# A change to a kernel

A Trainium2 kernel in raw Bass. Each change is traced through the code before it is run; then its result is given, and at the end why.

## The inputs

From the reference program:

~~~python
kernel_name = 'mk_vit_tower_d1_tok_img1024_r4_007efb'
~~~

The reference program's inputs, by name, type and shape:

~~~text
x: float32 [64, 3, 96, 96]
L0_tok_W: float32 [256, 768]
L0_tok_b: float32 [256]
L0_attn_g1: float32 [256]
L0_attn_b1: float32 [256]
L0_attn_Wa: float32 [256, 256]
L0_attn_ba: float32 [256]
L0_attn_Wb: float32 [256, 256]
L0_attn_bb: float32 [256]
L0_attn_Wc: float32 [256, 256]
L0_attn_bc: float32 [256]
L0_attn_g2: float32 [256]
L0_attn_b2: float32 [256]
L0_attn_W1: float32 [256, 1024]
L0_attn_bm1: float32 [1024]
L0_attn_W2: float32 [1024, 256]
L0_attn_bm2: float32 [256]
L0_ffn_w_q: float32 [256, 2048]
L0_ffn_bn_gamma: float32 [2048]
L0_ffn_bn_beta: float32 [2048]
L0_ffn_keys: float32 [8, 64, 2, 128]
L0_ffn_down_embed: float32 [4096, 256]
L0_ffn_up_embed: float32 [4096, 256]
~~~

## The kernel

This version passes the check below. Parts that the changes do not touch are left out, as marked.

~~~python
from contextlib import ExitStack
import numpy as np
import concourse.bass as bass
from concourse import mybir
ALU = mybir.AluOpType
ACT = mybir.ActivationFunctionType
AX_X = mybir.AxisListType.X
F32 = mybir.dt.float32
F16 = mybir.dt.float16
U32 = mybir.dt.uint32
P = 128
IMAGES, SEQ, DIM, PATCH = 64, 36, 256, 768
TOKENS = IMAGES * SEQ
TILES = TOKENS // P
HALVES = 2
BT = 3
BLK = BT * P
BPH = TILES // HALVES // BT
HT = BT * BPH
DC = DIM // P
KC = PATCH // P
HID = 1024
HC = HID // P
HEADS, NKEYS, TOPK = 8, 64, 8
PH = 2 * HEADS
QC = PH * P
PICKS = HEADS * TOPK
EA, EB = 128, 32
GB = 2
GT = GB * P
NBLK = TOKENS // GT
TURN_FIRST, TURN_AT = 11, 5
UP_FIRST = EB - 4
BQ = EB // 2
PAIRS = P // 2
PCH = PAIRS // 2
W_SCALE = 2.0 ** 15
EPS = 1e-5
STEPS = [("Y", 0), ("Y", 1), ("tG", 0), ("Y", 2), ("tG", 1), ("G", 0), ("tG", 2), ("G", 1), ("C", 0),
         ("G", 2), ("tM", 0), ("C", 1), ("Ma", 0), ("tM", 1), ("C", 2), ("Mb", 0), ("Ma", 1), ("tM", 2),
         ("Mb", 1), ("tF", 0), ("Ma", 2), ("S", 0), ("R", 0), ("Mb", 2), ("tF", 1), ("R", 1), ("tF", 2),
         ("R", 2)]
ROW_STEPS = [("Y", 0), ("Y", 1), ("Y", 2), ("G", 0), ("C", 0), ("G", 1), ("C", 1), ("G", 2), ("C", 2),
             ("M", 0), ("M", 1), ("M", 2)]
def numbered(*kinds):
    order = [s for s in STEPS if s[0] in kinds]
    return {s: n for n, s in enumerate(order)}, len(order)
ROW_USE, ROW_USES = numbered("Y", "Mb", "S")
COL_USE, COL_USES = numbered("tG", "tM", "tF", "C")
COLS_USE, COLS_USES = numbered("tG", "tM")
FREE_USE, FREES = numbered("tF", "C")
OUT_USE = {}
_n = 0
for _s in STEPS:
    if _s[0] in ("G", "Ma"):
        OUT_USE[_s] = _n
        _n += 3 * DC if _s[0] == "G" else HC
OUT_USES = _n
OB = 3
LOOP_CHAIN = 42
TOPK_LINKS, HOT_LINKS = 12, 4
assert OUT_USES % OB == 0
def vit_tower_kernel(nc, t):
    ctx = ExitStack()
    with ctx:
        def sem(name):
            return ctx.enter_context(nc.semaphore(name))
        def sb(name, shape, dt=F32):
            return ctx.enter_context(nc.sbuf_tensor(name, shape, dt))
        ps = ctx.enter_context(nc.psum_tensor("ps", [P, 8, 512], F32))
        down_w = sb("down_w", [P, DC, EB, EA])
        ident = sb("ident", [P, P])
        row_exp = sb("row_exp", [P, PICKS])
        neg_half = sb("neg_half", [P, PH])
        ARENA = 38144
        arena = sb("arena", [P, ARENA])
        at = [0]
        def carve(*shape, dt=F32):
            n = int(np.prod(shape)) // (2 if dt == F16 else 1)
            v = arena[:, at[0]:at[0] + n]
            at[0] += n
            assert at[0] <= ARENA, at[0]
            if dt != F32:
                v = v.bitcast(dt)
            if len(shape) == 2:
                v = v.rearrange("p (a b) -> p a b", a=shape[0])
            elif len(shape) == 3:
                v = v.rearrange("p (a b c) -> p a b c", a=shape[0], b=shape[1])
            elif len(shape) == 4:
                v = v.rearrange("p (a b c d) -> p a b c d", a=shape[0], b=shape[1], c=shape[2])
            return v
# ... lines 92 to 101 left out
        resid = carve(BPH, BT, DIM)
# ... lines 103 to 107 left out
        feat = carve(BPH, DC, BLK)
# ... lines 109 to 122 left out
        at[0] = 0
        up_w = carve(EB, DIM)
        iota_a = carve(EA, PCH, dt=F16)
        assert at[0] <= acts_at
        at[0] = acts_at
        acts = carve(2, EB, GT)
        hot_a = carve(2, EA, PCH, dt=F16)
        hot_b_hi = carve(2, 2 * EB, PCH, dt=F16)
        hot_b_lo = carve(2, 2 * EB, PCH, dt=F16)
        sims = carve(PH * NKEYS)
        pair_sums = carve(HEADS, TOPK * TOPK)
        out_row = carve(2, DIM)
        res_row = carve(2, DIM)
        picked = sims[:, :].rearrange("p (n j) -> p n j", j=TOPK)
        feat2 = sb("feat2", [P, 2, DC, GT])
        w_sim = sb("w_sim", [P, DC, PH * NKEYS])
# ... lines 139 to 150 left out
        mean_c = sb("mean_c", [P, DC])
# ... lines 152 to 155 left out
        q_scale = sb("q_scale", [P, PH])
        q_shift = sb("q_shift", [P, PH])
        q_tmp = sb("q_tmp", [P, PH])
        iota8 = sb("iota8", [P, TOPK])
        spare = sb("spare", [P, 1])
        zero_w = sb("zero_w", [P, P])
        iota_row = sb("iota_row", [P, EA], F16)
# ... lines 163 to 178 left out
        def row_slot(j):
            return ps[:, j // 2, (j % 2) * DIM:(j % 2) * DIM + DIM]
        def back_slot(j):
            return ps[:, 2 + j // 2, (j % 2) * DIM:(j % 2) * DIM + DIM]
        def col_slot(c):
            return ps[:, 2 + c, 0:BLK]
        def out_slot(n):
            return ps[:, 4 + n % OB, 0:BLK]
        moments = ps[:, 7, :]
        folded = ps[:, 2:6, :].rearrange("p a b -> p (a b)")
# ... lines 189 to 192 left out
        s_bar = sem("barrier_tables_in")
        s_tab = sem("down_table_in")
        s_up = sem("up_table_in")
        s_first_patch = [sem(f"first_patches_in{j}") for j in range(BT)]
        s_gatew = sem("gate_weights_in")
        s_mlpw = sem("mlp_weights_in")
        s_qw = sem("query_weights_in")
# ... lines 200 to 218 left out
        s_first = sem("first_column_ready")
# ... lines 220 to 226 left out
        s_bact = sem("barrier_act")
        s_qvf = sem("query_moment_free")
        s_f2 = [sem("features2_in0"), sem("features2_in1")]
        s_res = [sem("resid_in0"), sem("resid_in1")]
        s_sim = sem("sims_ready")
        s_simf = sem("sims_free")
        s_d = sem("down_ready")
        s_a = sem("acts_ready")
# ... lines 235 to 245 left out
        s_st = [sem("stored0"), sem("stored1")]
        block = ctx.enter_context(nc.Block())
        @block.sync
        def _(sp):
# ... lines 250 to 255 left out
            sp.dma_start(w_mlp1, t["w_mlp1"]).then_inc(s_mlpw, 16)
            sp.dma_start(w_mlp2, t["w_mlp2"]).then_inc(s_mlpw, 16)
            sp.dma_start(w_q, t["w_q"]).then_inc(s_qw, 16)
            sp.dma_start(down_w[:, :, :, :], t["down"]).then_inc(s_tab, 16)
            for k in range(BPH):
                sp.wait_ge(s_row, BT * (ROW_USE["Y", k] + 1))
                if k == 0:
# ... lines 263 to 282 left out
            for k in range(BPH):
                sp.wait_ge(s_sp2[k], 16 * (HALVES + 1))
                sp.wait_ge(s_sp1[k], 16 * (HALVES + 1))
            for r in range(2):
                sp.dma_start(res_row[:, r], t["resid"][:, r, :]).then_inc(s_res[r], 16)
            def block2(i, par, last):
                for r in range(2):
                    T = 2 * i + r
                    sp.wait_ge(s_of, T + 3)
                    sp.dma_start(t["out"][:, bass.ds(T, 1) if not isinstance(T, int) else slice(T, T + 1), :],
                                 out_row[:, r:r + 1, :]).then_inc(s_st[r], 16)
                    if not last:
                        sp.dma_start(res_row[:, r:r + 1, :],
                                     t["resid"][:, bass.ds(T + 2, 1) if not isinstance(T, int) else slice(T + 2, T + 3), :]) \
                            .then_inc(s_res[r], 16)
            def load2(i, par):
                sp.wait_ge(s_d, 16 * (i - 1))
                off = i * GT
                sp.dma_start(feat2[:, par], t["feat"][:, :, bass.ds(off, GT) if not isinstance(i, int) else slice(off, off + GT)]) \
                    .then_inc(s_f2[par], 16)
            for i in range(2):
                sp.wait_ge(s_sim, GB * (i + 1))
# ... lines 305 to 311 left out
            for i in range(NBLK - 3, NBLK):
                block2(i, i % 2, i == NBLK - 1)
            for r in range(2):
                sp.wait_ge(s_st[r], 16 + 16 * NBLK)
        @block.gpsimd
        def _(pool):
            chain = [0]
            def link(ins):
                chain[0] += 1
                ins.then_inc(s_pool, 1)
                pool.wait_ge(s_pool, chain[0])
            link(pool.memset(ident[:, :], 0.0))
            pool.affine_select(out=ident[:, :], in_=ident[:, :], compare_op=ALU.not_equal, fill=1.0,
                               base=0, pattern=[[-1, P]], channel_multiplier=1).then_inc(s_const, 1)
            pool.memset(row_exp[:, :], float(np.exp(1.0))).then_inc(s_const, 1)
            pool.memset(neg_half[:, :], -0.5).then_inc(s_const, 1)
            pool.iota(iota8[:, :], pattern=[[1, TOPK]], base=0, channel_multiplier=0,
                      allow_small_or_imprecise_dtypes=True).then_inc(s_const, 1)
            pool.iota(iota_row[:, :], pattern=[[1, EA]], base=0, channel_multiplier=0,
                      allow_small_or_imprecise_dtypes=True).then_inc(s_const, 1)
            pool.wait_ge(s_const, 5)
            def rstd_step(n):
                pool.wait_ge(s_var, n)
                pool.tensor_tensor(rstd[:, :], var_eps[:, :], neg_half[:, 0:BT], ALU.pow).then_inc(s_rstd, 1)
            with pool.Fori(0, HALVES) as hf:
                nv = [0]
                per_v = 4 * BPH
                def rstd_next():
                    nv[0] += 1
                    rstd_step(hf * per_v + nv[0])
                def centre(k):
                    pool.wait_ge(s_xn, hf * BPH + k + 1)
                    if k == 0:
                        pool.wait_ge(s_rowf, (hf * ROW_USES + ROW_USE["S", 0] + 2) * BT)
                    pool.tensor_tensor(centred[:, k], normed[:, k],
                                       shift.unsqueeze(1).to_broadcast([P, BT, DIM]), ALU.subtract) \
                        .then_inc(s_cen, 1)
                for kind, k in ROW_STEPS:
                    if kind == "Y":
                        rstd_next()
                        rstd_next()
                    elif kind == "C":
                        rstd_next()
                        pool.wait_ge(s_h2, hf * BPH + k + 1)
                        a = resid[:, k]
                        pool.tensor_tensor(a, a, embed[:, k], ALU.add).then_inc(s_pool, 1)
                        pool.wait_ge(s_pool, hf * BPH + k + 1 + chain[0])
                        pool.tensor_tensor(a, a, mlp_bias.unsqueeze(1).to_broadcast([P, BT, DIM]), ALU.add) \
                            .then_inc(s_base, 1)
                    elif kind == "M":
                        if k == 2:
                            centre(0)
                            centre(1)
                        rstd_next()
                centre(2)
                assert nv[0] == per_v
            pool.wait_ge(s_b, 4)
            pool.tensor_tensor(q_scale[:, :], q_vare[:, :], neg_half[:, :], ALU.pow).then_inc(s_bpool, 1)
            def exps_step(T):
                pool.wait_ge(s_ex, T + 1)
                pool.tensor_tensor(exps[:, :], row_exp[:, :], exps_in[:, :], ALU.pow).then_inc(s_e, 1)
            with pool.Fori(0, TILES) as T:
                exps_step(T)
        @block.scalar
        def _(act):
            loads = [("tok_b", tok_bias), ("pos", pos_row), ("mlp_b2", mlp_bias)]
            for name, dst in loads:
                act.dma_start(dst, t[name].to_broadcast([P, DIM])).then_inc(s_bp, 16)
            for name, dst in [("col_par", col_par[:, :, :]), ("gate_b", gate_bias[:, :, :]),
                              ("mlp_b1", hid_bias[:, :]), ("bn_par", bn_par[:, :, :])]:
# ... lines 382 to 386 left out
            with act.Fori(0, HALVES) as hf:
                for kind, k in STEPS:
# ... lines 389 to 404 left out
                    elif kind == "Ma":
                        for n in range(HC):
                            act.wait_ge(s_out, hf * OUT_USES + OUT_USE[kind, k] + n + 1)
                            nc.scalar.activation(hidden[:, n, :], out_slot(OUT_USE[kind, k] + n), ACT.Gelu,
                                                 bias=hid_bias[:, n:n + 1]).then_inc(s_outf, 1)
                    elif kind == "tF":
                        act.wait_ge(s_col, hf * COL_USES + COL_USE[kind, k] + 1)
                        act.wait_ge(s_sp2[k], hf * 16 + 16)
                        for c in range(DC):
                            ins = nc.scalar.activation(feat[:, k, c, :], col_slot(c), ACT.Copy,
                                                       accum_out=sums[:, c, bass.ds(hf * BPH + k, 1)])
                        ins.then_inc(s_colf, 1)
                        if k == 0:
                            act.wait_ge(s_colf, hf * FREES + FREE_USE[kind, k] + 2)
                            nc.scalar.activation(first_col[:, bass.ds(hf, 1), :],
                                                 feat[:, 0, :, 0:1].rearrange("p c o -> p o c"),
                                                 ACT.Copy).then_inc(s_first, 1)
                    elif kind == "S":
                        act.wait_ge(s_row, (hf * ROW_USES + ROW_USE[kind, 0] + 1) * BT)
                        nc.scalar.activation(shift, row_slot(0), ACT.Copy).then_inc(s_rowf, BT)
            def copy_turned(T):
                act.wait_ge(s_v, T + 1)
                for m in range(2):
                    p0 = m * PAIRS
                    ins = nc.scalar.activation(
                        turned[p0:p0 + PAIRS, :, :],
                        ps[p0:p0 + PAIRS, 6, 0:3 * P].rearrange("p (c n) -> p c n", c=3)[:, :, p0:p0 + PAIRS],
                        ACT.Copy)
                ins.then_inc(s_tv, 1)
            def gelus(i, par, first, end):
                for q in range(first, end):
                    act.wait_ge(s_d, 16 * i + q + 1)
                    nc.scalar.activation(acts[:, par, 2 * q:2 * q + 2, :],
                                         ps[:, q % 2, :].rearrange("p (b n) -> p b n", b=2),
                                         ACT.Gelu_apprx_tanh).then_inc(s_a, 1)
            act.wait_ge(s_cen, HALVES * BPH)
            gelus(0, 0, 0, BQ)
            act.wait_ge(s_bpe, 2)
            nc.scalar.activation(w_sim[:, :, :].rearrange("p c n -> p (c n)"), folded, ACT.Copy).then_inc(s_bact, 1)
            for k in range(BPH):
                act.wait_ge(s_sp1[k], 16 * (HALVES + 1))
                act.wait_ge(s_sp2[k], 16 * (HALVES + 1))
            gelus(1, 1, 0, TURN_FIRST)
            copy_turned(0)
            gelus(1, 1, TURN_FIRST, BQ)
            copy_turned(1)
            gelus(2, 0, 0, TURN_AT)
            copy_turned(2)
            gelus(2, 0, TURN_AT, BQ // 2)
            def full_block(i, par, more):
                copy_turned(2 * i + 1)
                gelus(i + 1, 1 - par, BQ // 2, BQ // 2 + TURN_AT)
                copy_turned(2 * i + 2)
                gelus(i + 1, 1 - par, BQ // 2 + TURN_AT, BQ)
                if more:
                    gelus(i + 2, par, 0, BQ // 2)
            with act.Fori(1, NBLK - 2, 2) as i:
                for n in range(2):
                    full_block(i + n, 1 - n, True)
            full_block(NBLK - 2, 1, False)
            copy_turned(TILES - 1)
        @block.tensor
        def _(pe):
# ... lines 468 to 476 left out
                def cols_free(step):
                    order = [x for x in STEPS if x in COL_USE]
                    before = order[order.index(step) - 1]
                    if before in COLS_USE:
                        pe.wait_ge(s_colsb, hf * COLS_USES + COLS_USE[before] + 1)
                    elif step == order[0]:
                        pe.wait_ge(s_colf, hf * FREES + 1)
                    else:
                        pe.wait_ge(s_colf, hf * FREES + FREE_USE[before] + 2)
                def turn(src, kind, k, ready):
                    pe.wait_ge(ready, hf * BPH + k + 1)
                    cols_free((kind, k))
                    for c in range(DC):
                        for j in range(BT):
                            ins = nc.tensor.transpose(col_slot(c)[:, j * P:(j + 1) * P],
                                                      src[:, k, j, c * P:(c + 1) * P], ident[:, :])
                    ins.then_inc(s_col, 1)
                def rows_free(kind, k, j):
                    pe.wait_ge(s_rowf, (hf * ROW_USES + ROW_USE[kind, k]) * BT + max(j + 1, 2))
# ... lines 496 to 561 left out
            def down(i, par, first, end):
                for q in range(first, end):
                    pe.wait_ge(s_a, 16 * i + q + 1)
                    for b in range(2):
                        for c in range(DC):
                            ins = nc.tensor.matmul(ps[:, q % 2, b * GT:(b + 1) * GT], down_w[:, c, 2 * q + b, :],
                                                   feat2[:, par, c, :], start=(c == 0), stop=(c == DC - 1))
                    ins.then_inc(s_d, 1)
            pe.sem_inc(s_a, 2)
            pe.wait_ge(s_tab, 16)
            pe.wait_ge(s_rowf, (HALVES * ROW_USES + 1) * BT)
            pe.wait_ge(s_b, 2)
            for c in range(DC):
                ins = nc.tensor.matmul(back_slot(0)[:, c * P:(c + 1) * P], delta[:, c:c + 1].to_broadcast([P, P]),
                                       ident[:, :], start=True, stop=True)
            ins.then_inc(s_bpe, 1)
            pe.wait_ge(s_f2[0], 16)
            down(0, 0, 0, 4)
            pe.wait_ge(s_qw, 16)
            pe.wait_ge(s_b, 3)
            for h in range(PH):
# ... lines 583 to 585 left out
                    ins = nc.tensor.matmul(ps[:, 4 + h % OB, 0:DIM + 1], w_q[:, c, h * P:(h + 1) * P],
                                           cov[:, c, :], start=(c == 0), stop=(c == DC - 1))
                ins.then_inc(s_mom, 1)
            down(0, 0, 4, BQ)
            pe.wait_ge(s_b, 6)
            pe.wait_ge(s_bar, 32)
            for c in range(DC):
# ... lines 593 to 608 left out
            def sim(i, par, tiles):
                for r in tiles:
                    pe.wait_ge(s_simf, 2 * i + r + 1)
                    for n in range(2):
                        for c in range(DC):
                            ins = nc.tensor.matmul(ps[:, 4 + n, :], feat2[:, par, c, r * P:(r + 1) * P],
                                                   w_sim[:, c, n * 512:(n + 1) * 512],
                                                   start=(c == 0), stop=(c == DC - 1))
                    ins.then_inc(s_sim, 1)
            def turn_picks(i, r):
                pe.wait_ge(s_pk, 2 * i + r + 1)
                pe.wait_ge(s_vf, 2 * i + r + 1)
                for m in range(3):
                    ins = nc.tensor.transpose(ps[:, 6, m * P:(m + 1) * P],
                                              picks[:, r, m, :, :].rearrange("p a b -> p (a b)"), ident[:, :])
                ins.then_inc(s_v, 1)
            def spread(i, r, between=None):
                for ch in range(PAIRS // 8):
                    if ch % 4 == 0:
                        pe.wait_ge(s_oh, (2 * i + r) * 2 + ch // 4 + 1)
                    pe.wait_ge(s_gf, (2 * i + r) * 8 + ch + 1)
                    for p in range(8):
                        tt = (ch % 4) * 8 + p
                        o = ps[:, 2 + ch % 2, p * 2 * EB:(p + 1) * 2 * EB]
                        nc.tensor.matmul(o, hot_a[:, ch // 4, :, tt], hot_b_hi[:, ch // 4, :, tt],
                                         start=True, stop=False)
                        ins = nc.tensor.matmul(o, hot_a[:, ch // 4, :, tt], hot_b_lo[:, ch // 4, :, tt],
                                               start=False, stop=True)
                    ins.then_inc(s_g, 1)
                    if between and ch % 2:
                        up(*between, UP_FIRST + ch // 2, UP_FIRST + ch // 2 + 1)
            def up(i, par, r, first, end):
                if first == 0:
                    pe.wait_ge(s_gf, (2 * i + r) * 8 + 8 + 2)
                    pe.wait_ge(s_of, 2 * i + r + 2)
                for b in range(first, end):
                    ins = nc.tensor.matmul(ps[:, 7, r * DIM:(r + 1) * DIM], acts[:, par, b, r * P:(r + 1) * P],
                                           up_w[:, b, :], start=(b == 0), stop=(b == EB - 1))
                if end == EB:
                    ins.then_inc(s_o, 1)
            sim(0, 0, [0])
            pe.wait_ge(s_f2[1], 16)
            down(1, 1, 0, 1)
            sim(0, 0, [1])
            down(1, 1, 1, TURN_FIRST)
# ... lines 654 to 660 left out
            sim(1, 1, [0])
            up(0, 0, 1, 0, UP_FIRST)
            sim(1, 1, [1])
            pe.wait_ge(s_f2[0], 32)
            down(2, 0, 0, TURN_AT)
            turn_picks(1, 0)
            down(2, 0, TURN_AT, BQ // 2)
            def full_block(i, par, loads):
                other = 1 - par
                spread(i, 0, (i - 1, other, 1))
                turn_picks(i, 1)
                up(i, par, 0, 0, UP_FIRST)
                spread(i, 1, (i, par, 0))
                sim(i + 1, other, [0])
                up(i, par, 1, 0, UP_FIRST)
                sim(i + 1, other, [1])
                down(i + 1, other, BQ // 2, BQ // 2 + TURN_AT)
                turn_picks(i + 1, 0)
                down(i + 1, other, BQ // 2 + TURN_AT, BQ)
                if loads is not None:
                    pe.wait_ge(s_f2[par], loads)
                    down(i + 2, par, 0, BQ // 2)
            with pe.Fori(1, NBLK - 2, 2) as i:
                for n in range(2):
                    full_block(i + n, 1 - n, i * 8 + (24 if n == 0 else 40))
            full_block(NBLK - 2, 1, None)
            last = NBLK - 1
            spread(last, 0, (last - 1, 1, 1))
            turn_picks(last, 1)
# ... lines 690 to 693 left out
        def _(dve):
            V = nc.vector
            V.memset(zero_w[:, :], 0.0).then_inc(s_dve, 1)
            def take_wait():
                return V.memset(spare[:, :], 0.0)
            for k in range(BPH):
                dve.sem_inc(s_sp1[k], 16)
            for r in range(2):
                dve.sem_inc(s_st[r], 16)
            dve.wait_ge(s_bp, 48)
            V.tensor_tensor(tok_bias, tok_bias, pos_row, ALU.add).then_inc(s_b, 1)
            dve.wait_ge(s_b, 1)
            with dve.Fori(0, HALVES) as hf:
                n_chain = [0]
                n_var = [0]
                def link(ins):
                    n_chain[0] += 1
                    ins.then_inc(s_dve, 1)
                    dve.wait_ge(s_dve, hf * LOOP_CHAIN + 1 + n_chain[0])
                def norm(src, dst, done):
                    for j in range(BT):
                        ins = V.bn_stats(stats[:, j, :], src[:, j, :])
                    link(ins)
                    take_wait()
                    for j in range(BT):
                        ins = V.bn_aggr(mv[:, j, :], stats[:, j, :])
                    link(ins)
                    V.tensor_scalar(var_eps[:, :], mv[:, :, 1], EPS, None, ALU.add).then_inc(s_var, 1)
                    n_var[0] += 1
                    dve.wait_ge(s_rstd, hf * (4 * BPH) + n_var[0])
                    for j in range(BT):
                        ins = V.tensor_scalar(dst[:, j, :], src[:, j, :], mv[:, j, 0:1], rstd[:, j:j + 1],
                                              ALU.subtract, ALU.mult)
                    if done is None:
                        link(ins)
                    else:
                        ins.then_inc(done, 1)
                for kind, k in ROW_STEPS:
# ... lines 732 to 764 left out
                        dve.wait_ge(s_colf, hf * FREES + FREE_USE[kind, k] + 2)
                        norm(resid[:, k], normed[:, k], s_h2)
                    elif kind == "M":
                        dve.wait_ge(s_base, hf * BPH + k + 1)
                        for j in range(BT):
                            dve.wait_ge(s_row, (hf * ROW_USES + ROW_USE["Mb", k]) * BT + max(j + 1, 2))
                            V.tensor_tensor(embed[:, k, j, :], row_slot(j), resid[:, k, j, :], ALU.add) \
                                .then_inc(s_rowf, 1)
# ... lines 773 to 776 left out
            done = [1 + HALVES * LOOP_CHAIN]
            def link(ins):
                done[0] += 1
                ins.then_inc(s_dve, 1)
                dve.wait_ge(s_dve, done[0])
            dve.wait_ge(s_colf, HALVES * FREES + 1)
            link(V.tensor_reduce(mean_c[:, :], sums[:, :, :], AX_X, ALU.add))
            link(V.tensor_scalar(mean_c[:, :], mean_c[:, :], 1.0 / TOKENS, None, ALU.mult))
            V.tensor_tensor(delta[:, :], mean_c[:, :], first_col[:, 0, :], ALU.subtract).then_inc(s_b, 1)
            dve.wait_ge(s_b, 2)
            dve.wait_ge(s_bpe, 1)
            dve.wait_ge(s_mom, HALVES * BPH)
            for c in range(DC):
                ins = V.tensor_scalar(outer[:, c, :], back_slot(0), delta[:, c:c + 1], None, ALU.mult)
            link(ins)
            link(V.tensor_copy(cov[:, :, DIM], mean_c[:, :]))
            V.scalar_tensor_tensor(out=cov[:, :, 0:DIM], in0=moments.rearrange("p (c n) -> p c n", c=DC),
                                   scalar=1.0 / TOKENS, in1=outer, op0=ALU.mult, op1=ALU.subtract) \
                .then_inc(s_b, 1)
            dve.wait_ge(s_bar, 32)
            dve.wait_ge(s_par, 16 * 4)
            for h in range(PH):
                dve.wait_ge(s_mom, HALVES * BPH + h + 1)
                if h:
                    dve.wait_ge(s_qvf, h)
# ... lines 802 to 859 left out
            def experts(r, lk):
                key_x, key_y = keys_xy[:, 0, :], keys_xy[:, 1, :]
                lk(V.tensor_scalar(upper[:, :], key_y, float(EB), None, ALU.is_ge))
                V.scalar_tensor_tensor(out=picks[:, r, 0, :, :],
                                       in0=key_x.unsqueeze(1).to_broadcast([P, 2, PICKS]), scalar=2.0,
                                       in1=upper[:, :].unsqueeze(1).to_broadcast([P, 2, PICKS]),
                                       op0=ALU.mult, op1=ALU.add)
                lk(V.scalar_tensor_tensor(out=picks[:, r, 1, 0, :], in0=upper[:, :], scalar=-float(EB),
                                          in1=key_y, op0=ALU.mult, op1=ALU.add))
                V.tensor_scalar(picks[:, r, 1, 1, :], picks[:, r, 1, 0, :], float(EB), None, ALU.add)
            def weights(T, r, lk):
                dve.wait_ge(s_e, T + 1)
                e3 = exps[:, :].rearrange("p (h k) -> p h k", h=HEADS)
                lk(V.tensor_reduce(norm_z[:, :], e3, AX_X, ALU.add))
                lk(V.reciprocal(inv_z[:, :], norm_z[:, :]))
                for m in range(2):
                    ins = V.scalar_tensor_tensor(out=picks[:, r, 2, m, :].rearrange("p (h k) -> p h k", h=HEADS),
                                                 in0=e3, scalar=W_SCALE,
                                                 in1=inv_z[:, :].unsqueeze(2).to_broadcast([P, HEADS, TOPK]),
                                                 op0=ALU.mult, op1=ALU.mult)
                ins.then_inc(s_pk, 1)
# ... lines 881 to 898 left out
            def products(i, par, r):
                dve.wait_ge(s_a, 16 * i + 16 + 2)
                for ch in range(PAIRS // 8):
                    dve.wait_ge(s_g, (2 * i + r) * 8 + ch + 1)
                    a = acts[:, par, :, r * P:(r + 1) * P].rearrange("p b (m t) -> p m b t", m=2)[
                        :, :, :, ch * 8:(ch + 1) * 8]
                    g = ps[:, 2 + ch % 2, :].rearrange("p (t m b) -> p m b t", m=2, b=EB)
                    V.tensor_tensor(a, a, g, ALU.mult).then_inc(s_gf, 1)
            def final(i, r):
                T = 2 * i + r
                dve.wait_ge(s_o, T + 1)
                dve.wait_ge(s_res[r], 16 * i + 16)
                dve.wait_ge(s_st[r], 16 * i + 16)
                V.scalar_tensor_tensor(out=out_row[:, r, :], in0=ps[:, 7, r * DIM:(r + 1) * DIM],
                                       scalar=1.0 / W_SCALE, in1=res_row[:, r, :], op0=ALU.mult,
                                       op1=ALU.add).then_inc(s_of, 1)
            def linker(first):
                n = [0]
                def lk(ins):
                    n[0] += 1
                    ins.then_inc(s_dve, 1)
                    dve.wait_ge(s_dve, first + n[0])
                return lk, n
            lk, n = linker(start_chain)
            def choices(i, par, lk):
                top_keys(2 * i + 2, lk)
                top_pairs(lk)
                experts(0, lk)
                top_keys(2 * i + 3, lk)
                weights(2 * i + 2, 0, lk)
                top_pairs(lk)
                experts(1, lk)
                hots(2 * i + 2, lk)
                weights(2 * i + 3, 1, lk)
# ... lines 933 to 947 left out
            def full_block(i, par, lk):
                products(i, par, 0)
                final(i - 1, 1)
                hots(2 * i + 1, lk)
                products(i, par, 1)
                final(i, 0)
                choices(i, par, lk)
# ... lines 955 to 970 left out
def kernel(x, L0_tok_W, L0_tok_b, L0_attn_g1, L0_attn_b1, L0_attn_Wa, L0_attn_ba, L0_attn_Wb, L0_attn_bb,
# ... lines 972 to 975 left out
    def rows(w):
        w = np.asarray(w)
        return w.reshape(-1, P, w.shape[1]).transpose(1, 0, 2)
    def columns(v):
        return np.asarray(v).reshape(-1, P).T
# ... lines 981 to 987 left out
    arrays = {
# ... lines 989 to 1000 left out
        "w_q_t": rows(w_q.T),
        "bn_par": np.stack([columns(L0_ffn_bn_gamma), columns(L0_ffn_bn_beta)], axis=1),
        "keys_t": np.asarray(L0_ffn_keys).transpose(3, 2, 0, 1).reshape(P, PH, NKEYS),
        "down": np.asarray(L0_ffn_down_embed).T.reshape(DC, P, EA, EB).transpose(1, 0, 3, 2),
        "up": np.asarray(L0_ffn_up_embed).reshape(EA, EB, DIM),
    }
    arrays = {"in_" + k: np.ascontiguousarray(v) for k, v in arrays.items()}
    nc = bacc.Bacc("TRN2", target_bir_lowering=False, num_devices=1)
    t = {k[3:]: nc.dram_tensor(k, v.shape, mybir.dt.from_np(v.dtype), kind="ExternalInput").ap()
         for k, v in arrays.items()}
    t["resid"] = nc.dram_tensor("resid_dram", (P, TILES, DIM), F32, kind="Internal").ap()
    t["feat"] = nc.dram_tensor("feat_dram", (P, DC, TOKENS), F32, kind="Internal").ap()
    out = nc.dram_tensor("out", (TOKENS, DIM), F32, kind="ExternalOutput").ap()
# ... lines 1014 to 1018 left out
~~~

## The check

Each version is built for the chip and then run in the instruction-level simulator with its race detector on. The run must end, and the outputs must be finite and agree with the reference within bounds. A version can fail by a data race, a semaphore race, a deadlock, NaN or inf, wrong values, a read of memory that it has not written, or a refusal by the build. The simulator fills memory that was never written with NaN and refuses most reads of bytes that still belong to an earlier tile. The race detector takes semaphore waits and drains, with what follows from them, as order. Queue order serves between TensorE's matmuls and transposes, except in the row-tile case below; on another engine it does not order a compute instruction's write after an earlier compute instruction's read, whatever the distance. It also counts as data races, when nothing orders them, two engines on one PSUM bank and 32-partition quadrant, reads included; two matmuls from different row tiles of one tiling mode into one bank and quadrant; and two Pool instructions in which different Q7 cores both read or both write the same 16 partitions, the cores being counted from each operand's start partition. A wait on an engine's compute instruction covers its earlier compute instructions. Most reads of SBUF or PSUM bytes last written under another tensor's name are refused, padding included.

## Change 1, to the kernel above

~~~diff
--- before.py
+++ after.py
@@ -34,8 +34,10 @@
 BQ = EB // 2
 PAIRS = P // 2
 PCH = PAIRS // 2
+X_SCALE = 2.0 ** 11
 W_SCALE = 2.0 ** 15
 EPS = 1e-5
+EXPONENT = 0x7F800000
 STEPS = [("Y", 0), ("Y", 1), ("tG", 0), ("Y", 2), ("tG", 1), ("G", 0), ("tG", 2), ("G", 1), ("C", 0),
          ("G", 2), ("tM", 0), ("C", 1), ("Ma", 0), ("tM", 1), ("C", 2), ("Mb", 0), ("Ma", 1), ("tM", 2),
          ("Mb", 1), ("tF", 0), ("Ma", 2), ("S", 0), ("R", 0), ("Mb", 2), ("tF", 1), ("R", 1), ("tF", 2),
@@ -49,6 +51,7 @@
 COL_USE, COL_USES = numbered("tG", "tM", "tF", "C")
 COLS_USE, COLS_USES = numbered("tG", "tM")
 FREE_USE, FREES = numbered("tF", "C")
+PART_PRODUCTS = [(w, x, c) for c in range(DC) for w, x in ((0, 0), (0, 1), (1, 0))]
 OUT_USE = {}
 _n = 0
 for _s in STEPS:
@@ -68,11 +71,13 @@
         def sb(name, shape, dt=F32):
             return ctx.enter_context(nc.sbuf_tensor(name, shape, dt))
         ps = ctx.enter_context(nc.psum_tensor("ps", [P, 8, 512], F32))
-        down_w = sb("down_w", [P, DC, EB, EA])
+        down_w = sb("down_w", [P, EB + 1, DC * EA])
+        down_parts = down_w[:, :, :].rearrange("p b n -> p (b n)").bitcast(F16) \
+            .rearrange("p (b h n) -> p b h n", b=EB + 1, h=2)
         ident = sb("ident", [P, P])
         row_exp = sb("row_exp", [P, PICKS])
         neg_half = sb("neg_half", [P, PH])
-        ARENA = 38144
+        ARENA = 37888
         arena = sb("arena", [P, ARENA])
         at = [0]
         def carve(*shape, dt=F32):
@@ -123,6 +128,8 @@
         at[0] = 0
         up_w = carve(EB, DIM)
         iota_a = carve(EA, PCH, dt=F16)
+        feat_parts = [carve(2, DC * GT, dt=F16)]
+        res_row = [carve(DIM)]
         assert at[0] <= acts_at
         at[0] = acts_at
         acts = carve(2, EB, GT)
@@ -131,8 +138,8 @@
         hot_b_lo = carve(2, 2 * EB, PCH, dt=F16)
         sims = carve(PH * NKEYS)
         pair_sums = carve(HEADS, TOPK * TOPK)
-        out_row = carve(2, DIM)
-        res_row = carve(2, DIM)
+        feat_parts.append(carve(2, DC * GT, dt=F16))
+        res_row.append(carve(DIM))
         picked = sims[:, :].rearrange("p (n j) -> p n j", j=TOPK)
         feat2 = sb("feat2", [P, 2, DC, GT])
         w_sim = sb("w_sim", [P, DC, PH * NKEYS])
@@ -156,6 +163,13 @@
         q_scale = sb("q_scale", [P, PH])
         q_shift = sb("q_shift", [P, PH])
         q_tmp = sb("q_tmp", [P, PH])
+        table_max = sb("table_max", [P, HALVES])
+        row_max = sb("row_max", [P, 1])
+        all_max = sb("all_max", [P, 1])
+        power = sb("power", [P, 1], U32)
+        inverse = sb("inverse", [P, 1], U32)
+        table_scale = sb("table_scale", [P, 1])
+        act_scale = sb("act_scale", [P, 1])
         iota8 = sb("iota8", [P, TOPK])
         spare = sb("spare", [P, 1])
         zero_w = sb("zero_w", [P, P])
@@ -193,6 +207,12 @@
         s_bar = sem("barrier_tables_in")
         s_tab = sem("down_table_in")
         s_up = sem("up_table_in")
+        s_scale = sem("table_scale_ready")
+        s_scaled = sem("table_scaled")
+        s_thi = sem("table_first_parts_ready")
+        s_split = sem("table_parts_ready")
+        s_fhi = sem("feature_first_parts_ready")
+        s_fsplit = sem("feature_parts_ready")
         s_first_patch = [sem(f"first_patches_in{j}") for j in range(BT)]
         s_gatew = sem("gate_weights_in")
         s_mlpw = sem("mlp_weights_in")
@@ -256,7 +276,7 @@
             sp.dma_start(w_mlp1, t["w_mlp1"]).then_inc(s_mlpw, 16)
             sp.dma_start(w_mlp2, t["w_mlp2"]).then_inc(s_mlpw, 16)
             sp.dma_start(w_q, t["w_q"]).then_inc(s_qw, 16)
-            sp.dma_start(down_w[:, :, :, :], t["down"]).then_inc(s_tab, 16)
+            sp.dma_start(down_w[:, 1:EB + 1, :], t["down"]).then_inc(s_tab, 16)
             for k in range(BPH):
                 sp.wait_ge(s_row, BT * (ROW_USE["Y", k] + 1))
                 if k == 0:
@@ -284,15 +304,16 @@
                 sp.wait_ge(s_sp2[k], 16 * (HALVES + 1))
                 sp.wait_ge(s_sp1[k], 16 * (HALVES + 1))
             for r in range(2):
-                sp.dma_start(res_row[:, r], t["resid"][:, r, :]).then_inc(s_res[r], 16)
+                sp.dma_start(res_row[r], t["resid"][:, r, :]).then_inc(s_res[r], 16)
             def block2(i, par, last):
                 for r in range(2):
                     T = 2 * i + r
                     sp.wait_ge(s_of, T + 3)
                     sp.dma_start(t["out"][:, bass.ds(T, 1) if not isinstance(T, int) else slice(T, T + 1), :],
-                                 out_row[:, r:r + 1, :]).then_inc(s_st[r], 16)
+                                 res_row[r].unsqueeze(1)).then_inc(s_st[r], 16)
                     if not last:
-                        sp.dma_start(res_row[:, r:r + 1, :],
+                        sp.wait_ge(s_st[r], 16 * i + 16)
+                        sp.dma_start(res_row[r].unsqueeze(1),
                                      t["resid"][:, bass.ds(T + 2, 1) if not isinstance(T, int) else slice(T + 2, T + 3), :]) \
                             .then_inc(s_res[r], 16)
             def load2(i, par):
@@ -312,7 +333,7 @@
             for i in range(NBLK - 3, NBLK):
                 block2(i, i % 2, i == NBLK - 1)
             for r in range(2):
-                sp.wait_ge(s_st[r], 16 + 16 * NBLK)
+                sp.wait_ge(s_st[r], 16 * NBLK)
         @block.gpsimd
         def _(pool):
             chain = [0]
@@ -365,13 +386,48 @@
                         rstd_next()
                 centre(2)
                 assert nv[0] == per_v
+            def split_table(q):
+                pool.wait_ge(s_d, q + 1)
+                scaled = down_w[:, bass.ds(2 * q + 1, 2), :]
+                pool.tensor_tensor(scaled, scaled, table_scale[:, :].unsqueeze(2).to_broadcast([P, 2, DC * EA]),
+                                   ALU.mult).then_inc(s_scaled, 1)
+                pool.wait_ge(s_scaled, q + 1)
+                for n in range(2):
+                    b = q * 2 + n
+                    hi = down_parts[:, bass.ds(b, 1), 0, :]
+                    pool.wait_ge(s_split, b + 1)
+                    pool.tensor_copy(hi, down_w[:, bass.ds(b + 1, 1), :]).then_inc(s_thi, 1)
+                    pool.wait_ge(s_thi, b + 1)
+                    pool.tensor_tensor(down_parts[:, bass.ds(b, 1), 1, :], down_w[:, bass.ds(b + 1, 1), :], hi,
+                                       ALU.subtract).then_inc(s_split, 1)
+            pool.wait_ge(s_scale, 1)
+            pool.sem_inc(s_split, 1)
+            with pool.Fori(0, 4) as q:
+                split_table(q)
             pool.wait_ge(s_b, 4)
             pool.tensor_tensor(q_scale[:, :], q_vare[:, :], neg_half[:, :], ALU.pow).then_inc(s_bpool, 1)
+            with pool.Fori(4, BQ) as q:
+                split_table(q)
             def exps_step(T):
                 pool.wait_ge(s_ex, T + 1)
                 pool.tensor_tensor(exps[:, :], row_exp[:, :], exps_in[:, :], ALU.pow).then_inc(s_e, 1)
-            with pool.Fori(0, TILES) as T:
-                exps_step(T)
+            def split_features(i, par):
+                pool.wait_ge(s_fhi, i)
+                pool.tensor_tensor(feat_parts[par][:, 1, :], feat2[:, par].rearrange("p c n -> p (c n)"),
+                                   feat_parts[par][:, 0, :], ALU.subtract).then_inc(s_fsplit, 1)
+            split_features(1, 1)
+            exps_step(0)
+            exps_step(1)
+            split_features(2, 0)
+            exps_step(2)
+            exps_step(3)
+            with pool.Fori(1, NBLK - 2, 2) as i:
+                for n in range(2):
+                    split_features(i + n + 2, 1 - n)
+                    exps_step(2 * (i + n) + 2)
+                    exps_step(2 * (i + n) + 3)
+            exps_step(TILES - 2)
+            exps_step(TILES - 1)
         @block.scalar
         def _(act):
             loads = [("tok_b", tok_bias), ("pos", pos_row), ("mlp_b2", mlp_bias)]
@@ -411,14 +467,14 @@
                         act.wait_ge(s_col, hf * COL_USES + COL_USE[kind, k] + 1)
                         act.wait_ge(s_sp2[k], hf * 16 + 16)
                         for c in range(DC):
-                            ins = nc.scalar.activation(feat[:, k, c, :], col_slot(c), ACT.Copy,
+                            ins = nc.scalar.activation(feat[:, k, c, :], col_slot(c), ACT.Copy, scale=X_SCALE,
                                                        accum_out=sums[:, c, bass.ds(hf * BPH + k, 1)])
                         ins.then_inc(s_colf, 1)
                         if k == 0:
                             act.wait_ge(s_colf, hf * FREES + FREE_USE[kind, k] + 2)
                             nc.scalar.activation(first_col[:, bass.ds(hf, 1), :],
                                                  feat[:, 0, :, 0:1].rearrange("p c o -> p o c"),
-                                                 ACT.Copy).then_inc(s_first, 1)
+                                                 ACT.Copy, scale=1.0 / X_SCALE).then_inc(s_first, 1)
                     elif kind == "S":
                         act.wait_ge(s_row, (hf * ROW_USES + ROW_USE[kind, 0] + 1) * BT)
                         nc.scalar.activation(shift, row_slot(0), ACT.Copy).then_inc(s_rowf, BT)
@@ -431,37 +487,48 @@
                         ps[p0:p0 + PAIRS, 6, 0:3 * P].rearrange("p (c n) -> p c n", c=3)[:, :, p0:p0 + PAIRS],
                         ACT.Copy)
                 ins.then_inc(s_tv, 1)
-            def gelus(i, par, first, end):
+            def split_features(i, par, loads):
+                act.wait_ge(s_f2[par], loads)
+                nc.scalar.activation(feat_parts[par][:, 0, :], feat2[:, par].rearrange("p c n -> p (c n)"),
+                                     ACT.Copy).then_inc(s_fhi, 1)
+            def gelus(i, par, first, end, scale):
                 for q in range(first, end):
                     act.wait_ge(s_d, 16 * i + q + 1)
                     nc.scalar.activation(acts[:, par, 2 * q:2 * q + 2, :],
                                          ps[:, q % 2, :].rearrange("p (b n) -> p b n", b=2),
-                                         ACT.Gelu_apprx_tanh).then_inc(s_a, 1)
+                                         ACT.Gelu_apprx_tanh, scale=scale).then_inc(s_a, 1)
             act.wait_ge(s_cen, HALVES * BPH)
-            gelus(0, 0, 0, BQ)
+            gelus(0, 0, 0, BQ, 1.0 / X_SCALE)
+            act.wait_ge(s_scale, 1)
             act.wait_ge(s_bpe, 2)
-            nc.scalar.activation(w_sim[:, :, :].rearrange("p c n -> p (c n)"), folded, ACT.Copy).then_inc(s_bact, 1)
+            nc.scalar.activation(w_sim[:, :, :].rearrange("p c n -> p (c n)"), folded, ACT.Copy,
+                                 scale=1.0 / X_SCALE).then_inc(s_bact, 1)
             for k in range(BPH):
                 act.wait_ge(s_sp1[k], 16 * (HALVES + 1))
                 act.wait_ge(s_sp2[k], 16 * (HALVES + 1))
-            gelus(1, 1, 0, TURN_FIRST)
+            split_features(1, 1, 16)
+            back = act_scale[:, 0:1]
+            gelus(1, 1, 0, TURN_FIRST, back)
             copy_turned(0)
-            gelus(1, 1, TURN_FIRST, BQ)
+            gelus(1, 1, TURN_FIRST, BQ, back)
+            split_features(2, 0, 32)
             copy_turned(1)
-            gelus(2, 0, 0, TURN_AT)
+            gelus(2, 0, 0, TURN_AT, back)
             copy_turned(2)
-            gelus(2, 0, TURN_AT, BQ // 2)
-            def full_block(i, par, more):
+            gelus(2, 0, TURN_AT, BQ // 2, back)
+            def full_block(i, par, loads):
                 copy_turned(2 * i + 1)
-                gelus(i + 1, 1 - par, BQ // 2, BQ // 2 + TURN_AT)
+                if loads is not None:
+                    split_features(i + 2, par, loads)
+                gelus(i + 1, 1 - par, BQ // 2, BQ // 2 + TURN_AT, back)
                 copy_turned(2 * i + 2)
-                gelus(i + 1, 1 - par, BQ // 2 + TURN_AT, BQ)
-                if more:
-                    gelus(i + 2, par, 0, BQ // 2)
+                gelus(i + 1, 1 - par, BQ // 2 + TURN_AT, BQ, back)
+                if loads is not None:
+                    gelus(i + 2, par, 0, BQ // 2, back)
             with act.Fori(1, NBLK - 2, 2) as i:
                 for n in range(2):
-                    full_block(i + n, 1 - n, True)
-            full_block(NBLK - 2, 1, False)
+                    full_block(i + n, 1 - n, i * 8 + (24 if n == 0 else 40))
+            full_block(NBLK - 2, 1, None)
             copy_turned(TILES - 1)
         @block.tensor
         def _(pe):
@@ -563,9 +630,20 @@
                 for q in range(first, end):
                     pe.wait_ge(s_a, 16 * i + q + 1)
                     for b in range(2):
+                        for n, (w, x, c) in enumerate(PART_PRODUCTS):
+                            ins = nc.tensor.matmul(ps[:, q % 2, b * GT:(b + 1) * GT],
+                                                   down_parts[:, 2 * q + b, w, c * EA:(c + 1) * EA],
+                                                   feat_parts[par][:, x, c * GT:(c + 1) * GT],
+                                                   start=(n == 0), stop=(n == len(PART_PRODUCTS) - 1))
+                    ins.then_inc(s_d, 1)
+            def first_down(first, end):
+                for q in range(first, end):
+                    pe.wait_ge(s_a, q + 1)
+                    for b in range(2):
                         for c in range(DC):
-                            ins = nc.tensor.matmul(ps[:, q % 2, b * GT:(b + 1) * GT], down_w[:, c, 2 * q + b, :],
-                                                   feat2[:, par, c, :], start=(c == 0), stop=(c == DC - 1))
+                            ins = nc.tensor.matmul(ps[:, q % 2, b * GT:(b + 1) * GT],
+                                                   down_w[:, 1 + 2 * q + b, c * EA:(c + 1) * EA],
+                                                   feat2[:, 0, c, :], start=(c == 0), stop=(c == DC - 1))
                     ins.then_inc(s_d, 1)
             pe.sem_inc(s_a, 2)
             pe.wait_ge(s_tab, 16)
@@ -574,9 +652,11 @@
             for c in range(DC):
                 ins = nc.tensor.matmul(back_slot(0)[:, c * P:(c + 1) * P], delta[:, c:c + 1].to_broadcast([P, P]),
                                        ident[:, :], start=True, stop=True)
+            ins = nc.tensor.matmul(back_slot(1)[:, 0:P], row_max[:, 0:1].to_broadcast([P, P]), ident[:, :],
+                                   start=True, stop=True)
             ins.then_inc(s_bpe, 1)
             pe.wait_ge(s_f2[0], 16)
-            down(0, 0, 0, 4)
+            first_down(0, 4)
             pe.wait_ge(s_qw, 16)
             pe.wait_ge(s_b, 3)
             for h in range(PH):
@@ -586,7 +666,7 @@
                     ins = nc.tensor.matmul(ps[:, 4 + h % OB, 0:DIM + 1], w_q[:, c, h * P:(h + 1) * P],
                                            cov[:, c, :], start=(c == 0), stop=(c == DC - 1))
                 ins.then_inc(s_mom, 1)
-            down(0, 0, 4, BQ)
+            first_down(4, BQ)
             pe.wait_ge(s_b, 6)
             pe.wait_ge(s_bar, 32)
             for c in range(DC):
@@ -647,7 +727,8 @@
                 if end == EB:
                     ins.then_inc(s_o, 1)
             sim(0, 0, [0])
-            pe.wait_ge(s_f2[1], 16)
+            pe.wait_ge(s_split, EB + 1)
+            pe.wait_ge(s_fsplit, 1)
             down(1, 1, 0, 1)
             sim(0, 0, [1])
             down(1, 1, 1, TURN_FIRST)
@@ -661,11 +742,11 @@
             sim(1, 1, [0])
             up(0, 0, 1, 0, UP_FIRST)
             sim(1, 1, [1])
-            pe.wait_ge(s_f2[0], 32)
+            pe.wait_ge(s_fsplit, 2)
             down(2, 0, 0, TURN_AT)
             turn_picks(1, 0)
             down(2, 0, TURN_AT, BQ // 2)
-            def full_block(i, par, loads):
+            def full_block(i, par, more):
                 other = 1 - par
                 spread(i, 0, (i - 1, other, 1))
                 turn_picks(i, 1)
@@ -677,13 +758,13 @@
                 down(i + 1, other, BQ // 2, BQ // 2 + TURN_AT)
                 turn_picks(i + 1, 0)
                 down(i + 1, other, BQ // 2 + TURN_AT, BQ)
-                if loads is not None:
-                    pe.wait_ge(s_f2[par], loads)
+                if more:
+                    pe.wait_ge(s_fsplit, i + 2)
                     down(i + 2, par, 0, BQ // 2)
             with pe.Fori(1, NBLK - 2, 2) as i:
                 for n in range(2):
-                    full_block(i + n, 1 - n, i * 8 + (24 if n == 0 else 40))
-            full_block(NBLK - 2, 1, None)
+                    full_block(i + n, 1 - n, True)
+            full_block(NBLK - 2, 1, False)
             last = NBLK - 1
             spread(last, 0, (last - 1, 1, 1))
             turn_picks(last, 1)
@@ -698,8 +779,6 @@
                 return V.memset(spare[:, :], 0.0)
             for k in range(BPH):
                 dve.sem_inc(s_sp1[k], 16)
-            for r in range(2):
-                dve.sem_inc(s_st[r], 16)
             dve.wait_ge(s_bp, 48)
             V.tensor_tensor(tok_bias, tok_bias, pos_row, ALU.add).then_inc(s_b, 1)
             dve.wait_ge(s_b, 1)
@@ -765,6 +844,12 @@
                         dve.wait_ge(s_colf, hf * FREES + FREE_USE[kind, k] + 2)
                         norm(resid[:, k], normed[:, k], s_h2)
                     elif kind == "M":
+                        if k == 2:
+                            dve.wait_ge(s_tab, 16)
+                            V.tensor_reduce(table_max[:, bass.ds(hf, 1)],
+                                            down_w[:, bass.ds(hf * (EB // HALVES) + 1, EB // HALVES), :]
+                                            .rearrange("p b n -> p (b n)"), AX_X, ALU.max,
+                                            apply_absolute_value=True)
                         dve.wait_ge(s_base, hf * BPH + k + 1)
                         for j in range(BT):
                             dve.wait_ge(s_row, (hf * ROW_USES + ROW_USE["Mb", k]) * BT + max(j + 1, 2))
@@ -779,9 +864,10 @@
                 done[0] += 1
                 ins.then_inc(s_dve, 1)
                 dve.wait_ge(s_dve, done[0])
+            link(V.tensor_reduce(row_max[:, :], table_max[:, :], AX_X, ALU.max))
             dve.wait_ge(s_colf, HALVES * FREES + 1)
             link(V.tensor_reduce(mean_c[:, :], sums[:, :, :], AX_X, ALU.add))
-            link(V.tensor_scalar(mean_c[:, :], mean_c[:, :], 1.0 / TOKENS, None, ALU.mult))
+            link(V.tensor_scalar(mean_c[:, :], mean_c[:, :], 1.0 / (TOKENS * X_SCALE), None, ALU.mult))
             V.tensor_tensor(delta[:, :], mean_c[:, :], first_col[:, 0, :], ALU.subtract).then_inc(s_b, 1)
             dve.wait_ge(s_b, 2)
             dve.wait_ge(s_bpe, 1)
@@ -793,6 +879,13 @@
             V.scalar_tensor_tensor(out=cov[:, :, 0:DIM], in0=moments.rearrange("p (c n) -> p c n", c=DC),
                                    scalar=1.0 / TOKENS, in1=outer, op0=ALU.mult, op1=ALU.subtract) \
                 .then_inc(s_b, 1)
+            link(V.tensor_reduce(all_max[:, :], back_slot(1)[:, 0:P], AX_X, ALU.max))
+            link(V.tensor_scalar(all_max[:, :], all_max[:, :], 2.0 ** -100, None, ALU.max))
+            link(V.tensor_scalar(power[:, :], all_max[:, :].bitcast(U32), EXPONENT, None, ALU.bitwise_and))
+            link(V.tensor_scalar(inverse[:, :], power[:, :], EXPONENT, None, ALU.bitwise_xor))
+            link(V.tensor_scalar(table_scale[:, :], inverse[:, :].bitcast(F32), 2.0 ** 13, None, ALU.mult))
+            V.tensor_scalar(act_scale[:, :], power[:, :].bitcast(F32), 2.0 ** -14 / X_SCALE, None, ALU.mult) \
+                .then_inc(s_scale, 1)
             dve.wait_ge(s_bar, 32)
             dve.wait_ge(s_par, 16 * 4)
             for h in range(PH):
@@ -908,9 +1001,8 @@
                 T = 2 * i + r
                 dve.wait_ge(s_o, T + 1)
                 dve.wait_ge(s_res[r], 16 * i + 16)
-                dve.wait_ge(s_st[r], 16 * i + 16)
-                V.scalar_tensor_tensor(out=out_row[:, r, :], in0=ps[:, 7, r * DIM:(r + 1) * DIM],
-                                       scalar=1.0 / W_SCALE, in1=res_row[:, r, :], op0=ALU.mult,
+                V.scalar_tensor_tensor(out=res_row[r], in0=ps[:, 7, r * DIM:(r + 1) * DIM],
+                                       scalar=1.0 / W_SCALE, in1=res_row[r], op0=ALU.mult,
                                        op1=ALU.add).then_inc(s_of, 1)
             def linker(first):
                 n = [0]
@@ -1001,7 +1093,8 @@
         "w_q_t": rows(w_q.T),
         "bn_par": np.stack([columns(L0_ffn_bn_gamma), columns(L0_ffn_bn_beta)], axis=1),
         "keys_t": np.asarray(L0_ffn_keys).transpose(3, 2, 0, 1).reshape(P, PH, NKEYS),
-        "down": np.asarray(L0_ffn_down_embed).T.reshape(DC, P, EA, EB).transpose(1, 0, 3, 2),
+        "down": np.asarray(L0_ffn_down_embed).T.reshape(DC, P, EA, EB).transpose(1, 3, 0, 2)
+                .reshape(P, EB, DC * EA),
         "up": np.asarray(L0_ffn_up_embed).reshape(EA, EB, DIM),
     }
     arrays = {"in_" + k: np.ascontiguousarray(v) for k, v in arrays.items()}
~~~

### Trace

1. The diff, hunk by hunk.
- Constants `X_SCALE`, `EXPONENT`, `PART_PRODUCTS` (6 products).
- `down_w` becomes [P, 33, 256] with an F16 view `down_parts`; `ARENA` goes from 38144 to 37888.
- `feat_parts[0]` and `res_row[0]` are carved below `acts_at`; `feat_parts[1]` and `res_row[1]` replace `out_row` and `res_row`.
- Seven small tensors and six semaphores are added.
- SP: the table goes to rows 1..32; the store reads `res_row[r]`; the `s_st` counts change.
- Pool: `split_table`, `split_features`, reordered `exps_step`.
- ACT: scales on `feat`, `first_col`, `w_sim` and the gelus; new `split_features`.
- PE: F16 `down`, `first_down`, a matmul into `back_slot(1)`; waits on `s_f2` are replaced by `s_split` and `s_fsplit`.
- DVE: the `s_st` seed is removed; `table_max`, `row_max` and the scale chain are added; `final` works in place.
- Host: `down` is laid out as [P, EB, DC*EA].

2. Do the carves fit? The old upper part is 16384+4096+2048+2048+1024+512+512+512 = 27136 words, so `acts_at` ≤ 38144−27136 = 11008. The new lower part is 8192+2048+512+256 = 11008. The new upper part is 26880, and 11008+26880 = 37888. Both asserts hold only if `acts_at` is exactly 11008. `down_w` gains 1024 bytes and the arena loses 1024. The value of `acts_at` and the first-phase carves are left out.

3. What do the new carves overlay?
- `res_row[1]` sits at 37632..37888, the first half of the old `res_row`, behind the same waits.
- `res_row[0]` moves to 10752..11008. It is loaded after `s_sp1` and `s_sp2` reach 48.
- `feat_parts[1]` (37120..37632) is first written after those same waits on ACT.
- `feat_parts[0]` is first written after `gelus(1, 1, TURN_FIRST, BQ, back)`.

The first-phase owners of these words are not printed, so this question stays open.

4. Is `table_max` read before it lands? Its reduce has no increment. The Pool calls `rstd_next()` for ("M", 2), which needs an `s_var` increment from a `norm` later on the DVE, and `norm` links on `s_dve`; the call itself is in lines left out. That wait covers the earlier reduce. hf=0 reads rows 1..16 and hf=1 rows 17..32, both after `s_tab` 16. Row 0 is not read.

5. Bank 2. `back_slot(1)[:, 0:P]` is columns 256..383. The matmul follows `pe.wait_ge(s_b, 2)`, and that increment comes after the linked `row_max` and the `s_colf` wait that frees the bank. Every matmul there has start and stop set, so clearing the bits harms nothing. `s_bpe` now rides on the last matmul, and the DVE reads after `s_bpe` 1. The next PE write into banks 2..5 follows `s_b` 6, which the DVE can only reach after the linked `all_max` read. ACT is on banks 0 and 1 meanwhile.

6. Scales. With biased exponent e, `power` = 2^(e−127). The xor gives exponent 255−e, so `inverse` = 2/power and `table_scale` = 2^14/power. Scaled entries stay below 2^15, inside F16. `act_scale` = power·2^−14/2^11 undoes both factors.
- A 256-wide row out of `norm` is bounded by √255 < 16, and 16·2048 = 32768 fits F16. The source of "tF" is left out.
- `mean_c`, `first_col`, `w_sim` and the block-0 gelus each divide by `X_SCALE` once.
- The dropped lo·lo product is about 2^−22 relative.

7. `split_table`, q=0.
- `s_d` 1 means `first_down` has finished rows 1 and 2; they are scaled, then `s_scaled` 1 is awaited.
- b=0: `s_split` 1 is the seed. hi goes to row 0, then after `s_thi` 1 lo goes to row 0, and `s_split` reaches 2.
- b=1 overwrites row 1 after `s_split` 2, which is the completion of the last read of row 1.
- q=7, b=14 waits for 15 before writing row 14. q=15, b=31 writes row 31 from row 32, and `s_split` ends at 33 = `EB + 1`, the PE's wait.

The DVE's reads of the table precede `s_scale` 1. The Trainium skill, "GPSIMD Engine Reference", warns that consecutive Pool instructions are no barrier between cores. Here every dependent pair has a wait, and all operands start at partition 0. `down_parts` is a view of `down_w`, so the name matches.

8. Can the table split block the barrier? q=0..3 need `s_d` 4, which `first_down(0, 4)` gives before the query matmuls. `s_scale` needs only `s_bpe` 1 and the first-phase `s_mom`. The Pool then serves `s_b` 4 before q=4..15, whose `s_d` come from `first_down(4, BQ)`. There is no cycle here.

9. Feature split counts. ACT splits blocks 1 to 8.
- Its `s_f2` values are 16 and 32, then 32 and 48 at i=1, 48 and 64 at i=3, 64 and 80 at i=5. Block 3 is the second load of parity 1 and block 8 the fifth of parity 0, which match.
- Block k is the k-th `s_fhi` and the k-th `s_fsplit`, as the Pool and the PE expect.
- `exps_step` covers 0..3, 4..15, then 16 and 17.

10. Is `feat_parts[par]` overwritten under a reader? For block 3, ACT has already waited `s_d` 32 in `gelus(1, 1, …, BQ)`, the end of `down(1)`. For block i+2 in general, `gelus(i, …, BQ)` waited 16i+16. The Pool's read of hi precedes `s_fsplit`, hence `down`, hence `s_d`. The Pool's write of lo follows `s_fhi` and inherits that order.

11. The removed `s_f2` waits on the PE. `sim(1, 1, …)` follows `s_fsplit` 1, which chains back through `s_fhi` 1 to `act.wait_ge(s_f2[par], loads)`. In the other direction, `load2` waits `s_d` 16(i−1), the end of `down(i−2)`. That lies behind both split reads and behind `sim(i−2)` in PE order.

12. Does the Pool's new order close a cycle? `split_features(i+2)` precedes `exps_step(2i+2)` and needs `copy_turned(2i+1)`, which rests on exps 2i+1, already issued. It also needs load i+2. The place of `load2` among the `block2` calls is left out. `final(i−1, 1)` needs `spread(i, 0)` and gelus of block i, all ahead of the ACT wait.

13. In-place `res_row`. At i=0, `final` waits `s_res` 16, the store follows `s_of`, and the reload follows `s_st` 16. At i=4 the values are 80 and 80. At i=8 there is no reload, and the last wait is 144 = 9 stores. Without the seed, 16i+16 means store i has landed, with one DMA in flight per semaphore. The dropped DVE wait on `s_st` is replaced by `s_res`, whose load sits behind `sp.wait_ge(s_st[r], 16 * i + 16)`.

14. Operand legality. The Pool touches only SBUF. PSUM is written only in fp32, and F16 matmul operands are paired with F16. The Trainium skill does not say whether the builder takes `apply_absolute_value`. Its DVE operands page describes immediates as raw 32-bit patterns in bit-vector mode, which fits `EXPONENT`.

15. No printed line gives a certain fault. The possible ones, in the order met, are a refusal over `acts_at` or the smaller arena, then a race on the words under `res_row[0]`. The exact fit at 11008 speaks against the first. The riskiest fully visible access is the overwrite of table row b, closed by `pool.wait_ge(s_split, b + 1)`. The version is expected to pass.

Verdict before the run: it passes the check (chance of passing: 68 in 100).

### Result

The version passed the check.

## Why change 1 passed

A near version failed with a data race:

~~~text
RaceCondition: Single-core race (core 0)
WRITE(down_w) without proper synchronization with prior op READ(down_w) which is Pool instruction #56, but this WRITE is only synchronized with Pool instructions through #55.
Prior Instruction I-435 :  PL TensorTensor out=[dt.float16@down_w_set:R[Pool_tmp_440][[16896, 128], [1, 256]]] in=[dt.float32@down_w_set:R[Pool_tmp_423][[8448, 128], [1, 256]], dt.float16@down_w_set:R[Pool_tmp_432][[16896, 128], [1, 256]]] op=AluOpType.subtract  update:S[table_parts_ready]++1
[cut]
~~~

From that version to this one:

~~~diff
--- before.py
+++ after.py
@@ -390,9 +390,11 @@
                 pool.wait_ge(s_d, q + 1)
                 scaled = down_w[:, bass.ds(2 * q + 1, 2), :]
-                pool.tensor_scalar(scaled, scaled, table_scale[:, 0:1], None, ALU.mult).then_inc(s_scaled, 1)
+                pool.tensor_tensor(scaled, scaled, table_scale[:, :].unsqueeze(2).to_broadcast([P, 2, DC * EA]),
+                                   ALU.mult).then_inc(s_scaled, 1)
                 pool.wait_ge(s_scaled, q + 1)
                 for n in range(2):
                     b = q * 2 + n
                     hi = down_parts[:, bass.ds(b, 1), 0, :]
+                    pool.wait_ge(s_split, b + 1)
                     pool.tensor_copy(hi, down_w[:, bass.ds(b + 1, 1), :]).then_inc(s_thi, 1)
                     pool.wait_ge(s_thi, b + 1)
@@ -400,4 +402,5 @@
                                        ALU.subtract).then_inc(s_split, 1)
             pool.wait_ge(s_scale, 1)
+            pool.sem_inc(s_split, 1)
             with pool.Fori(0, 4) as q:
                 split_table(q)
@@ -725,5 +728,5 @@
                     ins.then_inc(s_o, 1)
             sim(0, 0, [0])
-            pe.wait_ge(s_split, EB)
+            pe.wait_ge(s_split, EB + 1)
             pe.wait_ge(s_fsplit, 1)
             down(1, 1, 0, 1)
~~~

The change splits the table in place: the two F16 parts of table slice b (128 experts) are written into row b of `down_w`, made from row b+1. For b ≥ 1, row b still holds the fp32 data that the previous pass reads twice, last in the `ALU.subtract` that increments `s_split`. The copy into `hi` is therefore a write after a read on the Pool queue.

The check states that queue order does not order such a pair outside TensorE. The Trainium skill, "GPSIMD Engine Reference", also says that consecutive Pool instructions are no barrier between Q7 cores; here the read and the write are on the same partitions, so it is the check's rule that applies.

`pool.wait_ge(s_split, b + 1)` closes it. With the seed `pool.sem_inc(s_split, 1)`, the count stands at b+1 once subtract b−1 has completed. The count ends at 1+32 = 33, hence `pe.wait_ge(s_split, EB + 1)`.

The near version had no such wait. For even b its wait on `s_scaled`, set by a later Pool instruction, already covered subtract b−1, so the copies at odd b were left open. The scaling line also differs, but it writes rows that no earlier subtract reads. Its message names the prior read: I-435, the Pool subtract on `down_w` that updates `table_parts_ready`, Pool instruction #56. The write was synchronized only through #55, likely the copy covered by the `s_thi` wait. The writer is cut from the message; it is likely the next `tensor_copy` into `hi`. The kernel before the change had no Pool write to `down_w`. Whether the near version goes wrong on the chip: not run.

The trace in hindsight. The forecast was right. Step 7 decided it: `s_split` runs from the seed 1 to 33, and its wait guards row b, the line the near version lacked. Two steps contain a false sentence, though their conclusions stand. Step 5 says that the next PE write into banks 2..5 follows `s_b` 6, but the query matmuls into `ps[:, 4 + h % OB, 0:DIM + 1]` write banks 4 to 6 after `s_b` 3; for bank 2, the one that matters there, no printed write comes earlier. Step 11 says that the end of `down(i−2)` lies behind `sim(i−2)` in PE order, which fails for blocks 0 and 1: `sim(0, 0, [0])` comes after `first_down(4, BQ)`, and `sim(1, 1, …)` comes after all of `down(1)`. Those two reloads are likely ordered by `sp.wait_ge(s_sim, GB * (i + 1))`, after which lines are left out. Step 12 ("needs load i+2") holds.

Steps 2, 3, 4, 5, 6 and 12 rested partly on left-out lines: `acts_at`, the first-phase carves, the ("M", 2) `norm`, the increments up to `s_b` 6, the source of "tF", the place of `load2`. The pass settles, for the simulator, that the arena fits, that no race was reported under `res_row[0]` or `feat_parts[0]`, that nothing deadlocks, and that `apply_absolute_value` builds.

To carry over. When a Pool loop rewrites a buffer in place and pass b writes bytes that pass b−1 read, check that the write waits on the semaphore of that last read or of a later Pool compute instruction, or follows a Pool drain. If a seed increment is added for the first pass, recount every other wait on that semaphore.
